# A change to a kernel

A Trainium2 kernel in raw Bass. Each change is traced through the code before it is run; then its result is given, and at the end why.

## The inputs

The reference program's inputs, by name, type and shape:

~~~text
x: float32 [8, 256, 512]
ctx_2048: float32 [8, 256, 512]
L0_xattn_Wq: float32 [512, 512]
L0_xattn_Wk: float32 [128, 512]
L0_xattn_Wv: float32 [128, 512]
L0_xattn_Wfc: float32 [512, 512]
L0_xattn_bfc: float32 [512]
L0_ffn_gate_weight: float32 [8, 512]
L0_ffn_gate_w: float32 [8, 352, 512]
L0_ffn_up_w: float32 [8, 352, 512]
L0_ffn_down_w: float32 [8, 512, 352]
L0_ffn_sh_gate_w: float32 [704, 512]
L0_ffn_sh_up_w: float32 [704, 512]
L0_ffn_sh_down_w: float32 [512, 704]
~~~

## The kernel

This version passes the check below. Parts that the changes do not touch are left out, as marked.

~~~python
from contextlib import ExitStack
import concourse.bass as bass
from concourse import mybir
F32 = mybir.dt.float32
BF16 = mybir.dt.bfloat16
I32 = mybir.dt.int32
F16 = mybir.dt.float16
ALU = mybir.AluOpType
ACT = mybir.ActivationFunctionType
AX = mybir.AxisListType
P = 128
D = 512
KD = D // P
# ... lines 14 to 33 left out
BLOCKS, BT = 4, 512
TPB = BT // P
KQ = 1 + KD
# ... lines 37 to 43 left out
UNITS = BLOCKS * KD
# ... lines 45 to 58 left out
def build(nc, x, ctxT, wqT, wkvT, wfcT, bfc, gwT, wgu, wdn, out):
    def dram(name, shape, dt=F32):
        return nc.dram_tensor(name, shape, dt, kind="Internal").ap()
    q_parts = dram("q_parts", (2, KD, BLOCKS, P, BT), F16)
    k_parts = dram("k_parts", (2, BLOCKS, P, BT), F16)
# ... lines 64 to 70 left out
    x_blocks = x.rearrange("(n a p) d -> n p a d", a=TPB, p=P)
# ... lines 72 to 74 left out
    with ExitStack() as ctx:
# ... lines 76 to 80 left out
        bank = [psum[:, i * 512:(i + 1) * 512] for i in range(8)]
# ... lines 82 to 104 left out
        v_res = [words(at + n * v_words, v_words).rearrange("p (a g c) -> p a g c", a=TPB, g=GROUPS) for n in range(BLOCKS)]
        at += BLOCKS * v_words
# ... lines 107 to 113 left out
        x_in = [words(at + s * TPB * D, TPB * D).rearrange("p (a d) -> p a d", a=TPB) for s in range(3)]
# ... lines 115 to 121 left out
        wq_sb = words(at, KD * D).rearrange("p (k n) -> p k n", k=KD)
# ... lines 123 to 125 left out
        wq_words = words(at, KD * D)
        wq16 = wq_words.bitcast(F16).rearrange("p (s k n) -> p s k n", s=2, k=KD)
# ... lines 128 to 178 left out
        inv_now = sb("inv_now", [P, 2, 2])
        stats = sb("stats", [P, TPB, 6])
        mv = sb("mv", [P, TPB, 2])
        var_e = sb("var_e", [P, TPB])
        std = sb("std", [P, TPB])
        rs_a = sb("rs_a", [P, TPB])
        rs_b = sb("rs_b", [P, TPB])
        rstd = sb("rstd", [P, TPB])
        attn_u = [row(i).rearrange("p (a n) -> p a n", a=TPB) for i in range(2)]
        o_raw = [rows[:, at:at + SEQ] for at in (2 * D, 2 * D + SEQ, 5 * D, 5 * D + SEQ)]
        def small(at, n):
            return rows[:, 3 * D + at:3 * D + at + n]
        mx = [small(s * NM, NM) for s in range(2)]
        o_rec = small(2 * NM, TPB * HPG).rearrange("p (a h) -> p a h", a=TPB)
        kq_max, kq_top = small(80, 5), small(96, 5)
        kq_all = [small(88 + s, 1)[0:1] for s in range(2)]
        kq_exp, kq_scale_i, kq_inv_i = small(104, 5).bitcast(I32), small(112, 5).bitcast(I32), small(120, 5).bitcast(I32)
        kq_scale, kq_inv, exp_scale = small(112, 5), small(120, 5), small(128, BLOCKS)
# ... lines 197 to 202 stand in the diff
              .rearrange("p (s t) -> p s t", s=2) for s in range(2)]
        MXT = 2 * P
        res_in, x2_sb, xn2_sb = [row(0), row(1)], [row(2), row(3)], [row(4), row(5)]
        lnT = [row(6), row(7)]
        xb_sb = lnT
        ln16 = [zero_row[:].bitcast(F16), ln16_sb[:].bitcast(F16)]
        w_max_rows = row(6)[0:NE + SH, 0:P]
        tok_in, xT, mid, late = [row(0), row(1)], [row(2), row(3)], [row(4), row(5)], [row(6), row(7)]
        slot_in = late
        first_xT = [a.bitcast(F16) for a in a_in]
        xT = [x.bitcast(F16) for x in xT]
        late_xT = [x.bitcast(F16) for x in tok_in]
        gather_1, gather_2, res_out = [[words((4 * j + q) * D, D) for q in range(4)] for j in range(3)]
        cmp_a = rows[:, 4 * D:6 * D]
        cmp_b = rows[:, 6 * D:8 * D]
        h_sb = [sb(f"h{i}", [P, FP]) for i in range(2)]
        hT = [sb(f"hT{i}", [P, 2, NF, P], F16) for i in range(2)]
        route = sb("route", [P, 3, TILES, NE])
# ... lines 221 to 249 left out
        w_q, w_fc = sem("w_q"), sem("w_fc")
# ... lines 251 to 258 left out
        x_ld = [sem(f"x_ld{s}") for s in range(3)]
# ... lines 260 to 264 left out
        part1, rest_done = sem("part1"), sem("rest_done")
        xT_high, ln_scales, ln_pool = sem("xT_high"), sem("ln_scales"), sem("ln_pool")
        wq_square, wq_high, wq_low = sem("wq_square"), sem("wq_high"), sem("wq_low")
        kq_max_done, kq_t, kq_all_done, kq_row_done, kq_tt, kq_read, kq_scaled = (
            sem("kq_max_done"), sem("kq_t"), sem("kq_all_done"), sem("kq_row_done"), sem("kq_tt"), sem("kq_read"), sem("kq_scaled"))
# ... lines 270 to 275 left out
        nm_in = [sem(f"nm_in{s}") for s in range(4)]
        st_ready, exp_done, pv_ready, pv_evac = sem("st_ready"), sem("exp_done"), sem("pv_ready"), sem("pv_evac")
        attn_done = sem("attn_done")
        attn_st = [sem(f"attn_st{s}") for s in range(2)]
        a_ld = [sem(f"a_ld{s}") for s in range(2)]
        r_ld = [sem(f"r_ld{s}") for s in range(2)]
        ota_ready, ota_evac, fc_ready, xb_done = sem("ota_ready"), sem("ota_evac"), sem("fc_ready"), sem("xb_done")
        xb_ld = [sem(f"xb_ld{s}") for s in range(2)]
        xb_st = [sem(f"xb_st{s}") for s in range(2)]
        x2_done, ln2_done = sem("x2_done"), sem("ln2_done")
        lnt_ready, lnt_evac, gate_ready, gate_evac = sem("lnt_ready"), sem("lnt_evac"), sem("gate_ready"), sem("gate_evac")
        x2_stored = [sem(f"x2_stored{s}") for s in range(2)]
        xn2_stored = [sem(f"xn2_stored{s}") for s in range(2)]
        lnt_stored = [sem(f"lnt_stored{s}") for s in range(2)]
        max_ld = [sem(f"max_ld{s}") for s in range(4)]
        half_max_done, w_max_done, w_max_t, w_max_b0, w_max_b, w_max_tt, scale_done = (
            sem("half_max_done"), sem("w_max_done"), sem("w_max_t"), sem("w_max_b0"), sem("w_max_b"), sem("w_max_tt"), sem("scale_done"))
        gu_ld = [sem(f"gu_ld{s}") for s in range(3)]
        gu_first, gu_scaled, gu_cut, gu_cut_v = sem("gu_first"), sem("gu_scaled"), sem("gu_cut"), sem("gu_cut_v")
# ... lines 295 to 300 stand in the diff
        base_st = [sem(f"base_st{s}") for s in range(2)]
        g_ready, u_ready, sil_done, h_done = sem("g_ready"), sem("u_ready"), sem("sil_done"), sem("h_done")
        ht_ready, ht_evac, dn_done, y_evac = sem("ht_ready"), sem("ht_evac"), sem("dn_done"), sem("y_evac")
        slot_ld = [sem(f"slot_ld{s}") for s in range(2)]
        xt_ready, xt_evac = sem("xt_ready"), sem("xt_evac")
        y_st = [sem(f"y_st{s}") for s in range(2)]
        lx_ld, LX_SEEN = c_ld, (16, 32)
# ... lines 308 to 314 stand in the diff
        HT_BANK, XT_BANK = 6, 7
        def shared_inv(c):
            return w_inv[:, NE + c:NE + c + 1]
        block = ctx.enter_context(nc.Block())
        @block.sync
        def _(sp):
            def load_ctx(n):
                s = n % 2
                if n >= 2:
                    sp.wait_ge(v_ready, n - 1)
                if n == 0:
                    for k in range(KD):
                        sp.dma_start(wkv_sb[:, k, :], wkvT[:, k, :]).then_inc(c_first[k], 16)
                        sp.dma_start(cxT[s][:, k, :], ctxT[n, :, k, :]).then_inc(c_first[k], 16)
                else:
                    sp.dma_start(cxT[s], ctxT[n]).then_inc(c_ld[s], 16)
            def load_x_block(n):
                if n >= 3:
                    sp.wait_ge(xT_ready, TPB * (n - 2))
                sp.dma_start(x_in[n % 3], x_blocks[n]).then_inc(x_ld[n % 3], 16)
            def load_half(h):
# ... lines 336 to 344 stand in the diff
            for h in range(2):
                load_half(h)
            load_x_block(2)
            for h in range(2, 4):
                load_half(h)
            def store_parts(n, l):
                sp.wait_ge(rest_done, KQ + KQ * n + l + 1)
                dst = k_parts[:, n] if l == 0 else q_parts[:, l - 1, n]
                par = (KQ * n + l) % 3
                sp.dma_start(dst.rearrange("s p t -> p s t"), parts[par]).then_inc(parts_st[par], 16)
            def load_ring(i):
                if i >= 3:
                    sp.wait_ge(dn_max_done, i - 2)
                sp.dma_start(dn_raw(i % 3), wdn[i]).then_inc(ring_ld[i % 3], 16)
            def load_down(e):
                if e < NE - 1:
                    sp.dma_start(dn_raw(e + 1), wdn[e]).then_inc(dn_ld_late if e in (5, 6) else dn_ld, 16)
                else:
# ... lines 363 to 377 left out
            for n in range(BLOCKS):
                if n + 2 < BLOCKS:
                    load_ctx(n + 2)
                if n == 1:
                    load_x_block(3)
                for l in range(KQ):
                    store_parts(n, l)
                    if KQ * n + l + 4 < CUTS:
                        load_half(KQ * n + l + 4)
                    if (n, l) in first_units:
                        if n == 1:
                            for b in range(3):
                                sp.wait_ge(parts_st[b], FREE + 16 * len(range(b, KQ, 3)))
                            sp.wait_ge(kones, 2 * 4)
                        load_unit(0, first_units[n, l])
            for b in range(3):
                sp.wait_ge(parts_st[b], FREE + 16 * len(range(b, BLOCKS * KQ, 3)))
            sp.wait_ge(kq_ready, KQ * BLOCKS)
            def nm_rows(v):
                sp.wait_ge(nm_done, v + 1)
                for part in range(2):
                    sp.dma_start(q_st[v % 4][STACK + part:STACK + part + SIDE + 1:SIDE].rearrange("a g h t -> a (g h t)"),
                                 nm[v % 2][:, part, :]).then_inc(nm_in[v % 4], 16)
# ... lines 401 to 536 left out
            def store_out(t, done, q):
                sp.wait_ge(out_done, done + 1)
                sp.dma_start(tile_of(out_tiles, t), gather_2[q]).then_inc(out_st[q], 16)
# ... lines 540 to 552 left out
            for q in range(4):
                sp.wait_ge(out_st[q], OUT_SEEN[q] + 16 * EARLY // 2)
        @block.gpsimd
        def _(pool):
# ... lines 557 to 574 left out
            for n in range(BLOCKS):
# ... lines 576 to 578 left out
            pool.wait_ge(v_ones, 2 * BLOCKS)
# ... lines 580 to 584 left out
            for n in range(2, BLOCKS):
                pool.wait_ge(ln_scales, n - 1)
                for a in range(TPB):
                    nc.gpsimd.tensor_scalar(x_in[n % 3][:, a, :], x_in[n % 3][:, a, :], mvs[n % 2][:, a, 0:1],
# ... lines 589 to 618 left out
            pool.wait_ge(kq_ready, KQ * BLOCKS)
            pool.wait_ge(scale_done, 1)
            for b in range(3):
                pool.wait_ge(parts_st[b], FREE + 16 * len(range(b, BLOCKS * KQ, 3)))
# ... lines 623 to 628 left out
            def add_bias(t):
                pool.wait_ge(xb_ld[t % 2], t // 2 * 16 + 16)
                nc.gpsimd.tensor_tensor(xb_sb[t % 2], xb_sb[t % 2], bfc_sb, ALU.add).then_inc(xb_done, 1)
# ... lines 632 to 675 left out
                    pool.wait_ge(xt_ready, m - 1)
                nc.gpsimd.indirect_dma_start(
                    out=slot_in[m % 2], out_offset=None, in_=xn2_rows,
                    in_offset=bass.IndirectOffsetOnAxis(ap=slot_tok[:, m:m + 1], axis=0)).then_inc(slot_ld[m % 2], 16)
            pool.wait_ge(toks_done, 1)
            for s in range(2):
                pool.wait_ge(xn2_stored[s], FREE + 16 * TILES // 2)
            for m in range(SLOTS):
                gather_slot(m)
            for s in range(2):
                pool.wait_ge(y_st[s], FREE + 16 * ((SLOTS + 1 - s) // 2))
            for q in range(2 * EARLY):
                t, buf = q // 2 + q % 2 * EARLY, q % 4
                if q >= 4:
                    pool.wait_ge(out_st[buf], OUT_SEEN[buf] + 16 * (q // 4))
                for to, idx in ((gather_1[buf], p1_i), (gather_2[buf], p2_i)):
                    nc.gpsimd.indirect_dma_start(
                        out=to, out_offset=None, in_=slot_y,
# ... lines 694 to 699 stand in the diff
            def cut_first(n, l):
                par, uses = (KQ * n + l) % 3, (KQ * n + l) // 3
                act.wait_ge(kq_ready, KQ * n + l + 1)
                if l == 0:
                    act.wait_ge(kq_scaled, n + 2)
                act.wait_ge(parts_st[par], FREE + 16 * uses)
                nc.scalar.activation(parts[par][:, 0, :], bank[Q_BANKS[n][l - 1] if l else 0], ACT.Copy,
                                     scale=(kq_scale[:, n:n + 1] if l == 0 else Q_CUT)).then_inc(part1, 1)
            def std_block(n):
                act.wait_ge(var_done, n + 1)
                nc.scalar.activation(std[:], var_e[:], ACT.Sqrt).then_inc(std_done, 1)
            def square_half(h):
                act.wait_ge(max_ld[h % 4], 16 * (h // 4 + 1))
                nc.scalar.activation(max_stage[h % 4], max_stage[h % 4], ACT.Square,
                                     accum_out=half_max[:, h:h + 1]).then_inc(half_max_done, 1)
            def neg_max_rows(v, s, par):
                act.wait_ge(nm_done, v + 1)
                for part in range(2):
                    act.dma_start(q_st[s][STACK + part:STACK + part + SIDE + 1:SIDE].rearrange("a g h t -> a (g h t)"),
                                  nm[par][:, part, :]).then_inc(nm_in[s], 16)
            def xT_first(n, a):
                act.wait_ge(xT_ready, n * TPB + a + 1)
                nc.scalar.activation(xnT[n % 2][:, 0, :, a * P:(a + 1) * P],
                                     bank[XT_BANKS[a]].rearrange("p (k t) -> p k t", k=KD), ACT.Copy,
                                     scale=X_SCALE).then_inc(xT_high, 1)
            def wq_first(m):
                cols = slice(m * P, (m + 1) * P)
                nc.scalar.activation(wq16[:, 0, :, cols], wq_sb[:, :, cols], ACT.Copy,
                                     scale=kq_scale[:, WQ:WQ + 1]).then_inc(wq_high, 1)
            def v_out(n):
                act.wait_ge(v_ready, n + 1)
                act.wait_ge(v_ones, 2 * n + 2)
                nc.scalar.copy(v_res[n][:, :, :, 0:HD],
# ... lines 733 to 749 stand in the diff
                        xT_first(n, a)
                v_out(n)
# ... lines 752 to 767 stand in the diff
            def attn_out(G):
                act.wait_ge(pv_ready, G + 1)
                if G >= 4:
                    act.wait_ge(ot_ready, G // 2 - 1)
                nc.scalar.copy(o_raw[G % 4], bank[6][:, 0:SEQ]).then_inc(pv_evac, 1)
            for G in range(UNITS * UG):
                n = G // (UG * KD)
                for f in range(FILLS):
                    kt, pair = f // 2, f % 2
                    act.wait_ge(st_ready, G * FILLS + (f + 1))
                    if f == 0 and G >= 2:
                        act.wait_ge(pv_ready, G - 1)
                    nc.scalar.activation(probs[G % 2][:, kt, pair * 512:(pair + 1) * 512], bank[4 + f % 2], ACT.Exp,
                                         scale=exp_scale[:, n:n + 1]).then_inc(exp_done, 1)
                if G > 0:
                    attn_out(G - 1)
            attn_out(UNITS * UG - 1)
            def ot_evac(t, s):
# ... lines 786 to 795 left out
            def std2(t):
                act.wait_ge(var_done, t + (BLOCKS + 1))
# ... lines 798 to 833 left out
            def square(w, par):
                act.wait_ge(h_raw, w + 1)
                nc.scalar.activation(bank[GU_BANKS[par][0]][:, 0:F], h_sb[par][:, 0:F], ACT.Square,
                                     accum_out=h_sum[:, par:par + 1]).then_inc(h_square, 1)
# ... lines 838 to 854 left out
                    act.wait_ge(dn_ld_last, FC_SEEN + 48)
                dn_first(e, [dn_raw(e + 1)] if e < NE - 1 else [zero_row[:], ln16_sb[:], dn_tail[:]])
            def unit(w, par, inv, between=None):
                ht_out(w - 1, 1 - par)
                silu(w, par, inv)
                if between is not None:
                    between()
                square(w, par)
                hidden_scale(w, par)
            gate_out(TILES - 3, 1)
            lnt_out(TILES - 2, 0, TILES // 2 - 1)
            silu(0, 0, shared_inv(0))
            gate_out(TILES - 2, 0)
            square(0, 0)
            hidden_scale(0, 0)
            lnt_out(TILES - 1, 1, TILES // 2 - 1)
            ht_out(0, 0)
            silu(1, 1, shared_inv(1))
# ... lines 873 to 879 stand in the diff
            for w in range(2, B0):
                unit(w, w % 2, shared_inv(w % 2), None if w < CUT_W else lambda: cut_down(w - CUT_W))
            with act.Fori(B0 // 2, C0 // 2) as i:
                for par in range(2):
                    unit(i * 2 + par, par, inv_now[:, par, 0:1])
            unit(C0 - 1, 0, inv_now[:, 0, 0:1])
            with act.Fori(C0 // 2, (TOTAL - 1) // 2) as i:
                for par in range(2):
                    unit(i * 2 + (par + 1), 1 - par, shared_inv(par))
            ht_out(TOTAL - 1, 0)
        @block.tensor
        def _(pe):
            def project_k(n):
                if n > 0:
                    pe.wait_ge(rest_done, n * KQ + 1)
                    pe.wait_ge(c_ld[n % 2], 16 * ((n + 1) // 2))
                for k in range(KD):
# ... lines 897 to 900 left out
            def project_v(n, a):
                for k in range(KD):
                    mm = nc.tensor.matmul(bank[5][:, a * P:(a + 1) * P], cxT[n % 2][:, k, a * P:(a + 1) * P],
                                          wkv_sb[:, k, P:2 * P], start=(k == 0), stop=(k == KD - 1))
                if a == TPB - 1:
                    mm.then_inc(v_ready, 1)
            def project_q(n, m, between=None):
                if n > 0:
                    pe.wait_ge(rest_done, n * KQ + Q_BANKS[n][m] + 1)
                else:
                    pe.wait_ge(wq_low, m + 1)
                if n == BLOCKS - 1 and m == KD - 1:
                    pe.wait_ge(rest_done, (n + 1) * KQ + 2)
                if n == BLOCKS - 1 and Q_BANKS[n][m] == 3:
# ... lines 915 to 925 left out
            def top_transpose(c, at):
                nc.tensor.transpose(at[0:1, 0:P], kq_max[:, c:c + 1], ident[:]).then_inc(kq_t, 1)
            def top_back(i, at):
                pe.wait_ge(kq_row_done, i + 1)
                nc.tensor.transpose(at[:, P:P + 1], kq_row[i % 2], ident[0:1, 0:1]).then_inc(kq_tt, 1)
# ... lines 931 to 943 left out
            def unit_ready(v, s, n):
                pe.wait_ge(st_ld[s], (n + 1) * (16 * 2 * SIDES * len(PARTS_Q)))
            def max_transpose(v, par, to):
                pe.wait_ge(max_done, v * (2 * UG) + 2 * UG)
                nc.tensor.transpose(bank[to][0:NM, MXT:MXT + P], mx[par], ident[:]).then_inc(mxt_ready, 1)
            def x_transpose(n, a):
                if n < 2:
                    pe.wait_ge(ln_done, n * TPB + a + 1)
                else:
                    pe.wait_ge(ln_pool, (n - 2) * TPB + a + 1)
                if n > 0 and a >= 2:
                    pe.wait_ge(rest_done, n * KQ + a)
                for k in range(KD):
                    tr = nc.tensor.transpose(bank[XT_BANKS[a]][:, k * P:(k + 1) * P],
                                             x_in[n % 3][:, a, k * P:(k + 1) * P], ident[:])
                tr.then_inc(xT_ready, 1)
            for n in range(BLOCKS):
# ... lines 961 to 978 stand in the diff
                        max_transpose(0, 0, to=3)
# ... lines 980 to 999 stand in the diff
                if G * FILLS + f >= 2:
                    pe.wait_ge(exp_done, G * FILLS + f - 1)
                lo, hi = SIDE * side, SIDE * side + ROWS
                nc.tensor.matmul(bank[4 + side].rearrange("p (h t) -> p h t", h=HH),
                                 k_st[s][lo:hi, g, b * SEQ + kt * P:b * SEQ + (kt + 1) * P],
                                 q_st[s][lo:hi, g, :, b * SEQ:(b + 1) * SEQ], start=True, stop=True,
                                 tile_position=(lo, 0)).then_inc(st_ready, 1)
            def pv_part(G, kt):
                u, j = G // UG, G % UG
                g, b = j // UB, j % UB
                pe.wait_ge(exp_done, G * FILLS + 2 * kt + 2)
                if kt == 0 and G > 0:
                    pe.wait_ge(pv_evac, G)
                v_now = v_res[u // KD][:, b * UB + kt, MG * (u % KD) + g, :]
                for c in range(HPG):
                    mm = nc.tensor.matmul(bank[6][VW * c:VW * (c + 1), 0:SEQ], v_now,
                                          probs[G % 2][:, kt, c * SEQ:(c + 1) * SEQ],
                                          start=(kt == 0), stop=(kt == 1), tile_position=(0, VW * c))
                if kt == 1:
                    mm.then_inc(pv_ready, 1)
            def pair_transpose(G):
                pe.wait_ge(pv_evac, G + 2)
                if G == 0:
                    pe.wait_ge(scale_done, 1)
                else:
                    pe.wait_ge(attn_done, G)
                if G % UG == 2:
                    pe.wait_ge(nm_done, min(G // UG + 3, UNITS))
                for b in range(UB):
                    for qt in range(2):
                        tr = nc.tensor.transpose(bank[7][:, (2 * b + qt) * P:(2 * b + qt + 1) * P],
                                                 o_raw[(G + b) % 4][:, qt * P:(qt + 1) * P], ident[:])
                tr.then_inc(ot_ready, 1)
            pe.wait_ge(rest_done, KQ * BLOCKS + 1)
            unit_ready(2, 2, 0)
# ... lines 1035 to 1041 stand in the diff
                u, j = G // UG, G % UG
                has_max, has_next = u + 2 < UNITS, u + 1 < UNITS
                score_fill(G, 2)
                if has_max and G > 0:
                    if j == 0:
                        unit_ready(u + 2, (u + 2) % 4, (u + 2) // 4)
                    max_fill(u + 2, (u + 2) % 4, j, 0)
                score_fill(G, 3)
                if G > 0:
                    pv_part(G - 1, 1)
                if j % 2 == 1 and G > 2:
# ... lines 1053 to 1059 stand in the diff
                        pe.wait_ge(rest_done, KQ * (BLOCKS + 1))
                    max_fill(u + 2, (u + 2) % 4, j, 1)
                if G + 1 < UNITS * UG:
                    score_fill(G + 1, 1)
                if j == 0 and has_next:
                    if G > 0:
                        pe.wait_ge(attn_done, G - 2)
                    max_transpose(u + 1, (u + 1) % 2, 7)
                pv_part(G, 0)
                if G == 1:
                    pe.wait_ge(w_max_done, 1)
                    pe.wait_ge(nm_done, 2)
                    nc.tensor.transpose(bank[7][0:NE + SH, 0:P], w_max[:], ident[:]).then_inc(w_max_t, 1)
                if G == 2:
                    pe.wait_ge(w_max_b, 1)
                    nc.tensor.transpose(bank[7][:, P:P + NE + SH], w_max_first,
                                        ident[0:NE + SH, 0:NE + SH]).then_inc(w_max_tt, 1)
            LAST = UNITS * UG - 1
# ... lines 1078 to 1289 left out
        def _(dve):
# ... lines 1291 to 1298 left out
            def newton(link, n, r):
# ... lines 1300 to 1306 left out
                link(nc.vector.tensor_scalar(b, b, -0.5, 1.5, ALU.mult, ALU.add))
# ... lines 1308 to 1311 left out
            dve.sem_inc(rest_done, KQ)
# ... lines 1313 to 1317 left out
            def norm_block(n):
                s = n % 3
                dve.wait_ge(x_ld[s], 16 * (n // 3 + 1))
                for a in range(TPB):
                    st = nc.vector.bn_stats(stats[:, a, :], x_in[s][:, a, :])
# ... lines 1323 to 1327 left out
                nc.vector.tensor_scalar(var_e[:], mean_var[:, :, 1], EPS, None, ALU.add).then_inc(var_done, 1)
# ... lines 1329 to 1333 left out
                for a in range(TPB):
                    nc.vector.tensor_scalar(x_in[s][:, a, :], x_in[s][:, a, :], mean_var[:, a, 0:1], scale[:, a:a + 1],
# ... lines 1336 to 1343 left out
            def k_top(n):
                dve.wait_ge(kq_ready, KQ * n + 1)
                nc.vector.tensor_reduce(kq_max[:, n:n + 1], bank[0], AX.X, ALU.max,
                                        apply_absolute_value=True).then_inc(kq_max_done, 1)
# ... lines 1348 to 1352 left out
            def top_scale(i, c, at):
                col = slice(c, c + 1)
                dve.wait_ge(kq_tt, i + 1)
                nc.vector.tensor_scalar(kq_top[:, col], at[:, P:P + 1], 2.0 ** -100, None, ALU.max).then_inc(kq_read, 1)
                dve.wait_ge(kq_read, i + 1)
                bits = kq_top[:, col].bitcast(I32)
                if c == WQ:
                    link(nc.vector.tensor_scalar(kq_exp[:, col], bits, 0.5, float(127 << 22), ALU.mult, ALU.add))
                    bits = kq_exp[:, col]
                link(nc.vector.tensor_scalar(kq_exp[:, col], bits, 0x7F800000, None, ALU.bitwise_and))
                top = TOP_EXP if c == WQ else K_TOP
                nc.vector.tensor_scalar(kq_scale_i[:, col], kq_exp[:, col], -1.0, float((2 * 127 + top) << 23), ALU.mult, ALU.add)
                link(nc.vector.tensor_scalar(kq_inv_i[:, col], kq_exp[:, col], float(top << 23), None, ALU.subtract))
                nc.vector.engine_nop().then_inc(kq_scaled, 1)
            def exp_factor(n):
                link(nc.vector.tensor_scalar(exp_scale[:, n:n + 1], kq_inv[:, n:n + 1], kq_inv[:, WQ:WQ + 1],
                                             SCALE / X_SCALE / Q_CUT, ALU.mult, ALU.mult))
            def cut_rest(n, l):
                par = (KQ * n + l) % 3
                dve.wait_ge(part1, n * KQ + l + 1)
                nc.vector.scalar_tensor_tensor(parts[par][:, 1, :], bank[Q_BANKS[n][l - 1] if l else 0], kq_scale[:, n:n + 1] if l == 0 else Q_CUT,
                                               parts[par][:, 0, :], ALU.mult, ALU.subtract).then_inc(rest_done, 1)
            def xT_rest(n, a):
                dve.wait_ge(xT_high, n * TPB + a + 1)
                here = slice(a * P, (a + 1) * P)
                nc.vector.scalar_tensor_tensor(xnT[n % 2][:, 1, :, here], bank[XT_BANKS[a]].rearrange("p (k t) -> p k t", k=KD),
                                               X_SCALE, xnT[n % 2][:, 0, :, here], ALU.mult, ALU.subtract).then_inc(xT_free, 1)
# ... lines 1380 to 1386 stand in the diff
                nc.vector.scalar_tensor_tensor(nm[par][:, 1, :], bank[at][0:NM, MXT:MXT + P], -1.0 / ONE, nm[par][:, 0, :],
                                               ALU.mult, ALU.subtract).then_inc(nm_done, 1)
            def wq_rest(m):
                cols = slice(m * P, (m + 1) * P)
                dve.wait_ge(wq_high, m + 1)
                nc.vector.scalar_tensor_tensor(wq16[:, 1, :, cols], wq_sb[:, :, cols], kq_scale[:, WQ:WQ + 1],
                                               wq16[:, 0, :, cols], ALU.mult, ALU.subtract).then_inc(wq_low, 1)
# ... lines 1394 to 1420 stand in the diff
                if n < 2:
                    norm_block(1 + n)
                for l in range(1, KQ):
                    if v >= 0:
                        reduce(v, v, l - 1, 0, (6, 6))
                        if l > 1:
                            cut_rest(n, l - 1)
                        reduce(v, v, l - 1, 1, (6, 6))
                    else:
                        cut_rest(n, l)
                    if n == 1 and l == 2:
                        norm_block(3)
                if v >= 0:
                    cut_rest(n, KQ - 1)
            links = first_link.count[0]
            def normalise(G):
                u, g = G // UG, G % UG // UB
# ... lines 1438 to 1451 left out
            assert CUTS == KQ * BLOCKS
            link = chain(links)
            def expert_scales():
                dve.wait_ge(w_max_tt, 1)
                link(nc.vector.tensor_scalar(w_max[:], bank[7][:, P:P + NE + SH], 2.0 ** -100, None, ALU.max))
                link(nc.vector.tensor_scalar(w_exp[:], w_max[:].bitcast(I32), 0.5, float(127 << 22), ALU.mult, ALU.add))
                link(nc.vector.tensor_scalar(w_exp[:], w_exp[:], 0x7F800000, None, ALU.bitwise_and))
                nc.vector.tensor_scalar(w_scale_i[:], w_exp[:], -1.0, float((2 * 127 + TOP_EXP) << 23), ALU.mult, ALU.add)
# ... lines 1460 to 1492 left out
            def residual_norm(t, s, n):
# ... lines 1494 to 1497 left out
                nc.vector.tensor_tensor(x2_sb[s], bank[2 + s][:], res_in[s], ALU.add).then_inc(x2_done, 1)
# ... lines 1499 to 1501 left out
                nc.vector.tensor_scalar(var_e[:, 0:1], mv[:, 0, 1:2], EPS, None, ALU.add).then_inc(var_done, 1)
                if not (isinstance(t, int) and t < 2):
                    cut_rows(t - 2, s)
                dve.wait_ge(std_done, t + (BLOCKS + 1))
# ... lines 1506 to 1509 left out
            def down_scales(link):
# ... lines 1511 to 1513 left out
                nc.vector.tensor_scalar(dn_scale_i[:], dn_exp[:], -1.0, float((2 * 127 + TOP_EXP) << 23), ALU.mult, ALU.add)
# ... lines 1515 to 1545 left out
            def hidden_factor(w, par):
                dve.wait_ge(h_square, w + 1)
                nc.vector.tensor_scalar(h_scale_i[:, par:par + 1], h_sum[:, par:par + 1].bitcast(I32), -0.5, ROOT_BITS,
                                        ALU.mult, ALU.add).then_inc(h_factor, 1)
# ... lines 1550 to 1559 left out
            def add_down(w, par, to):
                dve.wait_ge(dn_done, w + 1)
                dve.wait_ge(y_factor, w + 1)
                nc.vector.scalar_tensor_tensor(to, bank[Y_BANKS[par]][:], y_scale[:, par:par + 1], to,
                                               ALU.mult, ALU.add).then_inc(y_evac, 1)
            def shared_dn_inv(c):
                return dn_inv[:, NE + c:NE + c + 1]
            def softmax_in():
                dve.wait_ge(gate_evac, TILES)
                link(nc.vector.tensor_reduce(t_tile[:, 0, :], logits, AX.X, ALU.max))
                nc.vector.tensor_tensor(score, logits, bc(t_tile[:, 0, :], 2, NE), ALU.subtract).then_inc(soft_in, 1)
            def softmax_out():
                dve.wait_ge(soft_exp, 1)
                link(nc.vector.tensor_reduce(t_tile[:, 1, :], score, AX.X, ALU.add))
# ... lines 1574 to 1585 left out
            def rank_groups():
                link(nc.vector.tensor_tensor(equal, equal, bc(lower[:, 0:GR, 0:GR], 1, TILES), ALU.mult))
                link(nc.vector.tensor_tensor(before, before, equal, ALU.add))
                link(nc.vector.tensor_reduce(grank[:], before, AX.X, ALU.add))
            def mask_groups():
# ... lines 1591 to 1594 left out
                link(nc.vector.tensor_scalar(reverse[:], iota_f[:, 0:NE], -1.0, float(NE), ALU.mult, ALU.add))
# ... lines 1596 to 1602 left out
            def without_first():
                link(nc.vector.scalar_tensor_tensor(pos, run_a[:], -2.0, score, ALU.mult, ALU.add))
            def selected():
                nc.vector.tensor_tensor(sel[:], run_a[:], run_b[:], ALU.add).then_inc(sel_done, 1)
                dve.wait_ge(sel_done, 1)
                link(nc.vector.tensor_tensor(wsel[:], score, sel[:], ALU.mult))
            def running_sums():
# ... lines 1610 to 1614 left out
                while d < TILES:
                    nc.vector.tensor_copy(dst[:, 0:d, :], src[:, 0:d, :])
                    link(nc.vector.tensor_tensor(dst[:, d:, :], src[:, d:, :], src[:, 0:TILES - d, :], ALU.add))
                    src, dst, d = dst, src, 2 * d
                return src, tot, pre
            def expert_tiles(src):
# ... lines 1621 to 1623 left out
                link(nc.vector.tensor_reduce(cnt[:, 0, :], full, AX.X, ALU.add))
                link(nc.vector.tensor_copy(cnt[:, 1, :], cnt[:, 0, :]))
            def expert_starts():
                a, b, d = 1, 2, 1
                while d < NE:
                    nc.vector.tensor_copy(cnt[:, b, 0:d], cnt[:, a, 0:d])
                    link(nc.vector.tensor_tensor(cnt[:, b, d:], cnt[:, a, d:], cnt[:, a, 0:NE - d], ALU.add))
# ... lines 1631 to 1634 left out
            def place(src, tot, pre):
                link(nc.vector.tensor_tensor(pos, src[:], tot, ALU.subtract))
                link(nc.vector.tensor_tensor(pos, pos, pre, ALU.add))
                link(nc.vector.tensor_tensor(pos, pos, bc(cnt[:, 3, :], 1, TILES), ALU.add))
                link(nc.vector.tensor_tensor(pos, pos, sel[:], ALU.mult))
            def place_pairs():
                nc.vector.tensor_reduce(t_tile[:, 0, :], pos, AX.X, ALU.max)
                link(nc.vector.tensor_reduce(t_tile[:, 1, :], pos, AX.X, ALU.add))
# ... lines 1643 to 1646 left out
            def token_weights():
                link(nc.vector.tensor_tensor(run_a[:], run_a[:], wsel[:], ALU.mult))
                nc.vector.tensor_reduce(w1[:], run_a[:], AX.X, ALU.add)
                link(nc.vector.tensor_tensor(run_b[:], wsel[:], run_a[:], ALU.subtract))
                link(nc.vector.tensor_reduce(w2[:], run_b[:], AX.X, ALU.add))
            cmp_e = tile_cmp[:].rearrange("p (m e) -> p m e", e=NE)
            def slot_ends(tile_ends):
                ends = bc(tile_ends, 1, SLOTS + 1)
                link(nc.vector.tensor_tensor(cmp_e, bc(iota_f[:], 2, NE), ends, ALU.is_ge))
                link(nc.vector.tensor_reduce(slot_e[:, 0, :], cmp_e, AX.X, ALU.add))
# ... lines 1657 to 1663 left out
            def slot_scales(which):
                link(nc.vector.tensor_reduce(inv_slot[:, :, which], picked, AX.X, ALU.add))
# ... lines 1666 to 1825 left out
            def early_out(m, q, n, base_):
# ... lines 1827 to 1829 left out
                dve_link(nc.vector.scalar_tensor_tensor(res_out[q], gather_1[q], w1[:, bass.ds(m, 1)], res_out[q],
                                                        ALU.mult, ALU.add))
                nc.vector.scalar_tensor_tensor(gather_2[q], gather_2[q], w2[:, bass.ds(m, 1)], res_out[q],
                                               ALU.mult, ALU.add).then_inc(out_done, 1)
# ... lines 1834 to 1839 left out
            def late_out(m, q, n, base_):
# ... lines 1841 to 1843 left out
                dve_link(nc.vector.scalar_tensor_tensor(res_out[q], gather_1[q], w1[:, bass.ds(m + EARLY, 1)],
                                                        res_out[q], ALU.mult, ALU.add))
                nc.vector.scalar_tensor_tensor(gather_2[q], gather_2[q], w2[:, bass.ds(m + EARLY, 1)], res_out[q],
                                               ALU.mult, ALU.add).then_inc(out_done, 1)
# ... lines 1848 to 1885 left out
def _inputs(x, ctx, Wq, Wk, Wv, Wfc, bfc, gate, gate_w, up_w, down_w, sh_gate, sh_up, sh_down):
# ... lines 1887 to 1893 left out
    ctxT = np.ascontiguousarray(ctx.reshape(T, D).T.reshape(KD, P, BLOCKS, BT).transpose(2, 1, 0, 3))
# ... lines 1895 to 1902 left out
    return {
        "x": np.ascontiguousarray(x.reshape(T, D)), "ctxT": ctxT, "wqT": contraction_first(sides_first(Wq)),
# ... lines 1905 to 1923 left out
~~~

## The check

Each version is built for the chip and then run in the instruction-level simulator with its race detector on. The run must end, and the outputs must be finite and agree with the reference within bounds. A version can fail by a data race, a semaphore race, a deadlock, NaN or inf, wrong values, a read of memory that it has not written, or a refusal by the build. The simulator fills memory that was never written with NaN and refuses most reads of bytes that still belong to an earlier tile.

## Change 1, to the kernel above

~~~diff
--- before.py
+++ after.py
@@ -197,6 +197,7 @@
         kq_row = [small(136 + s * P, P)[0:1] for s in range(2)]
         mvs = [mv[:], small(400, 2 * TPB).rearrange("p (a c) -> p a c", c=2)]
         rstds, warm = [rstd[:], small(408, TPB)], small(416, TPB)
+        wq_squares = small(420, 2)
         WQ = BLOCKS
         w_max_first = small(136 + P, P)[0:NE + SH]
         nm = [rows[0:NM, 4 * D + s * P:4 * D + (s + 1) * P].bitcast(F16)
@@ -295,6 +296,8 @@
         ln16_done, xt_first = sem("ln16_done"), sem("xt_first")
         soft_in, soft_exp, sel_done, pre_ready, slots_done, offs_done = (
             sem("soft_in"), sem("soft_exp"), sem("sel_done"), sem("pre_ready"), sem("slots_done"), sem("offs_done"))
+        wq_ld, NM_SEEN = nm_in[0:2], (16, 16, 0, 0)
+        wq_squared, SOFT_SEEN = soft_in, 2
         iotas, hot_ready, table_ready, toks_done = sem("iotas"), sem("hot_ready"), sem("table_ready"), sem("toks_done")
         dn_ld_last, FC_SEEN = w_fc, 48
         x2_ld, sx_ld, MAX_SEEN = max_ld[0:2], max_ld[2:4], 16 * CUTS // 4
@@ -308,7 +311,7 @@
         cx2_ld, CX2_SEEN = c_first, 32
         gat_ld = [sem(f"gat_ld{q}") for q in range(4)]
         out_done = sem("out_done")
-        out_st, OUT_SEEN = x_ld + [w_q], (32, 16, 16, 16)
+        out_st, OUT_SEEN = x_ld + [w_q], (32, 16, 16, 0)
         B0, C0 = PA, PA + PB
         GU_BANKS = [(0, 1), (2, 3)]
         Y_BANKS = [4, 5]
@@ -336,9 +339,9 @@
                 if h >= 4:
                     sp.wait_ge(half_max_done, h - 3)
                 sp.dma_start(max_stage[h % 4], wgu[h // 2, :, h % 2 * HALF:(h % 2 + 1) * HALF]).then_inc(max_ld[h % 4], 16)
-            load_x_block(0)
             load_ctx(0)
-            sp.dma_start(wq_sb, wqT).then_inc(w_q, 16)
+            for s in range(2):
+                sp.dma_start(wq_sb[:, 2 * s:2 * s + 2, :], wqT[:, 2 * s:2 * s + 2, :]).then_inc(wq_ld[s], 16)
             sp.wait_ge(c_first[KD - 1], 32)
             load_x_block(1)
             load_ctx(1)
@@ -694,6 +697,7 @@
                         in_offset=bass.IndirectOffsetOnAxis(ap=idx[:, t:t + 1], axis=0)).then_inc(gat_ld[buf], 16)
         @block.scalar
         def _(act):
+            act.dma_start(x_in[0], x_blocks[0]).then_inc(x_ld[0], 16)
             for stored in parts_st + lnt_stored:
                 act.sem_inc(stored, FREE)
             act.wait_ge(consts, 2)
@@ -733,17 +737,22 @@
                                bank[5].rearrange("p (a g c) -> p a g c", a=TPB, g=GROUPS)).then_inc(v_free, 1)
             nc.scalar.activation(warm, ident[:, 0:TPB], ACT.Sqrt)
             std_block(0)
-            act.wait_ge(w_q, 16)
-            nc.scalar.activation(wq_words, wq_sb.rearrange("p k n -> p (k n)"), ACT.Square,
-                                 accum_out=kq_max[:, WQ:WQ + 1]).then_inc(wq_square, 1)
+            def wq_square_part(s):
+                act.wait_ge(wq_ld[s], 16)
+                nc.scalar.activation(wq_words[:, 2 * s * D:2 * (s + 1) * D], wq_sb[:, 2 * s:2 * s + 2, :].rearrange("p k n -> p (k n)"),
+                                     ACT.Square, accum_out=wq_squares[:, s:s + 1]).then_inc(wq_squared, 1)
+            SQUARES = ((1, 1, 1, 1, 0), (2, 1, 1, 1, 0), (2, 2, 1, 1, 0), (2, 1, 1, 1, 0))
+            h = 0
             for n in range(BLOCKS):
                 if n == 0:
-                    xT_first(0, 0)
+                    wq_square_part(0)
+                    for a in range(2):
+                        xT_first(0, a)
+                    wq_square_part(1)
+                    for a in range(2, TPB):
+                        xT_first(0, a)
                     act.wait_ge(kq_scaled, 1)
-                    wq_first(0)
-                    for a in range(1, TPB):
-                        xT_first(0, a)
-                    for m in range(1, KD):
+                    for m in range(KD):
                         wq_first(m)
                 else:
                     for a in range(TPB):
@@ -752,16 +761,16 @@
                 cut_first(n, 0)
                 if n == BLOCKS - 1:
                     neg_max_rows(0, 0, 0)
+                for i in range(SQUARES[n][0]):
+                    square_half(h)
+                    h += 1
                 if n < 2:
                     std_block(1 + n)
-                square_half(KQ * n)
                 for l in range(1, KQ):
                     cut_first(n, l)
-                    if n < BLOCKS - 1:
-                        square_half(KQ * n + l)
-                    elif l < KQ - 1:
-                        for h in ((16, 17), (18,), (19,))[l - 1]:
-                            square_half(h)
+                    for i in range(SQUARES[n][l]):
+                        square_half(h)
+                        h += 1
                     if n == 1 and l == 2:
                         std_block(3)
                         nc.scalar.activation(warm, ident[:, 0:TPB], ACT.Exp)
@@ -873,7 +882,7 @@
             gate_out(TILES - 1, 1)
             square(1, 1)
             hidden_scale(1, 1)
-            act.wait_ge(soft_in, 1)
+            act.wait_ge(soft_in, 1 + SOFT_SEEN)
             nc.scalar.activation(score, score, ACT.Exp).then_inc(soft_exp, 1)
             TOTAL = PA + PB + PC
             assert TOTAL % 2 == 1 and B0 % 2 == 0 and C0 % 2 == 1
@@ -961,18 +970,18 @@
                 last = n == BLOCKS - 1
                 project_k(n)
                 if n == 0:
-                    for a in range(3):
-                        project_v(n, a)
+                    for a in range(TPB):
+                        x_transpose(0, a)
+                    project_v(0, 0)
+                    project_v(0, 1)
                     pe.wait_ge(consts, 2)
                     pe.wait_ge(wq_square, 1)
                     top_transpose(WQ, bank[3])
+                    project_v(0, 2)
+                    top_back(0, bank[3])
                     pe.wait_ge(kq_max_done, 1)
                     top_transpose(0, bank[4])
-                    project_v(n, 3)
-                    top_back(0, bank[3])
-                    top_back(1, bank[4])
-                    for a in range(TPB):
-                        x_transpose(n, a)
+                    project_v(0, 3)
                 else:
                     if last:
                         pe.wait_ge(rest_done, n * KQ + 4)
@@ -980,20 +989,22 @@
                     for a in range(TPB):
                         x_transpose(n, a)
                     pe.wait_ge(v_free, n + 1)
+                    pe.wait_ge(rest_done, n * KQ + KQ)
+                    pe.wait_ge(kq_max_done, n + 1)
+                    top_transpose(n, bank[4])
                     project_v(n, 0)
                     project_v(n, 1)
-                    pe.wait_ge(kq_max_done, n + 1)
-                    pe.wait_ge(rest_done, n * KQ + KQ)
-                    top_transpose(n, bank[4])
+                    top_back(n + 1, bank[4])
                     project_v(n, 2)
                     project_v(n, 3)
-                    top_back(n + 1, bank[4])
                 pe.wait_ge(xT_free, (n + 1) * TPB)
                 v = n - 2
                 if v >= 0:
                     unit_ready(v, v, 0)
                 for m in range(KD):
                     project_q(n, m, between=(lambda qt: max_fill(v, v, m, qt, (6, 6))) if v >= 0 else None)
+                    if n == 0 and m == 0:
+                        top_back(1, bank[4])
             def score_fill(G, f):
                 u, j = G // UG, G % UG
                 s, g, b, kt, side = u % 4, j // UB, j % UB, f // 2, f % 2
@@ -1035,7 +1046,7 @@
             max_fill(2, 2, 0, 0)
             pe.wait_ge(rest_done, KQ * BLOCKS + 4)
             pe.wait_ge(v_free, BLOCKS + 1)
-            pe.wait_ge(nm_in[0], 32)
+            pe.wait_ge(nm_in[0], 32 + NM_SEEN[0])
             for f in range(2):
                 score_fill(0, f)
             for G in range(UNITS * UG):
@@ -1053,7 +1064,7 @@
                     pair_transpose(G - 3)
                 if G + 1 < UNITS * UG:
                     if j == UG - 1:
-                        pe.wait_ge(nm_in[(u + 1) % 4], (u + 1) // 4 * 32 + 32)
+                        pe.wait_ge(nm_in[(u + 1) % 4], (u + 1) // 4 * 32 + 32 + NM_SEEN[(u + 1) % 4])
                     score_fill(G + 1, 0)
                 if has_max:
                     if G == 0:
@@ -1380,7 +1391,7 @@
             def neg_max_part(v, par, at=7):
                 dve.wait_ge(mxt_ready, v + 1)
                 if v >= 2:
-                    dve.wait_ge(nm_in[(v - 2) % 4], (v - 2) // 4 * 32 + 32)
+                    dve.wait_ge(nm_in[(v - 2) % 4], (v - 2) // 4 * 32 + 32 + NM_SEEN[(v - 2) % 4])
                 nc.vector.tensor_scalar(nm[par][:, 0, :], bank[at][0:NM, MXT:MXT + P], -1.0 / ONE, None,
                                         ALU.mult).then_inc(nm_first, 1)
                 dve.wait_ge(nm_first, v + 1)
@@ -1394,27 +1405,33 @@
             norm_block(0)
             for n in range(BLOCKS):
                 v = n - 2
-                k_top(n)
                 if n == 0:
+                    k_top(0)
+                    for a in range(2):
+                        xT_rest(0, a)
+                    dve.wait_ge(wq_squared, 2)
+                    nc.vector.tensor_tensor(kq_max[:, WQ:WQ + 1], wq_squares[:, 0:1], wq_squares[:, 1:2],
+                                            ALU.add).then_inc(wq_square, 1)
                     top_of_all(0, bank[3])
+                    xT_rest(0, 2)
+                    top_scale(0, WQ, bank[3])
+                    xT_rest(0, 3)
+                    wq_rest(0)
                     top_of_all(1, bank[4])
-                    top_scale(0, WQ, bank[3])
+                    wq_rest(1)
                     top_scale(1, 0, bank[4])
                     exp_factor(0)
-                    xT_rest(0, 0)
-                    wq_rest(0)
-                    for a in range(1, TPB):
-                        xT_rest(0, a)
-                    wq_rest(1)
                     cut_rest(0, 0)
                     wq_rest(2)
                     wq_rest(3)
                 else:
+                    k_top(n)
                     if n == BLOCKS - 1:
                         neg_max_part(0, 0, at=3)
-                    for a in range(TPB):
+                    for a in range(3):
                         xT_rest(n, a)
                     top_of_all(n + 1, bank[4])
+                    xT_rest(n, 3)
                     top_scale(n + 1, n, bank[4])
                     exp_factor(n)
                     cut_rest(n, 0)
~~~

### Trace

1. Hunks in order.
- `wq_squares = small(420, 2)` is new.
- `wq_ld = nm_in[0:2]`, `NM_SEEN (16,16,0,0)`, and `wq_squared = soft_in` with 2 seen.
- `OUT_SEEN[3]` goes from 16 to 0 (`w_q`).
- sync: the block 0 x load leaves; the wq load splits in two on `wq_ld[s]`.
- scalar: takes the x block 0 DMA on `x_ld[0]`.
- scalar: the square of wq is in two parts, `wq_first` moves behind all `xT_first`, and `SQUARES` reschedules `square_half`. The softmax wait becomes 3.
- tensor: block 0 transposes x before the scale chain, with `top_back(1)` after `project_q(0, 0)`. Later blocks move `top_transpose`/`top_back`.
- tensor and vector: `nm_in` waits are raised by `NM_SEEN`.
- vector: a new add into `kq_max[:, WQ]`; `xT_rest`, `wq_rest` and top steps are interleaved anew.

2. Space of `wq_squares`. Neighbours in the small row: `kq_row` 136..391, `mvs` 400..407, `rstds` 408..411, `warm` 416..419. The new pair takes 420..421, below 512. Scalar writes both columns by `accum_out` before `wq_squared` reaches 2; vector reads only after `dve.wait_ge(wq_squared, 2)`. The operands are [P,1] SBUF, legal on vector.

3. wq loads. Each DMA covers `[:, 2s:2s+2, :]`, 1024 words per partition. The scalar part s waits `nm_in[s] >= 16` and reads exactly that half. Output `wq_words[:, 1024s:1024(s+1)]` overlaps `wq16`, which `wq_first` writes later. That is behind `kq_scaled >= 1`, which follows both squares through vector and tensor. `wq_rest` follows `wq_high`, so its write is ordered too.

4. Could an `nm_in` wait be met by the wrong increments? `nm_in[0]`: 16 from wq, then 32 from unit 0 makes 48; tensor waits 32+16 = 48. For unit 4 the wait is 32+32+16 = 80, and the total is 80. `nm_in[1]`: G=3 waits 48. `nm_in[2]` is unchanged at 32. Vector's `neg_max_part(2)` waits 48, for v=6 it waits `nm_in[0]` 80, for v=7 `nm_in[1]` 80. The first unit's increments come after `nm_done`, which is downstream of scalar's 16-waits. No early wait is ambiguous.

5. `soft_in`: two scalar increments, then one vector increment from `softmax_in`; scalar waits 3. Vector waited for 2 long before it adds its own. `w_q` has no load left, and its only printed early waiter is removed, so `OUT_SEEN[3] = 0` agrees with out_st counts. `wq_square` still rises once, now from vector.

6. x block 0. Scalar adds 16 to `x_ld[0]`; `norm_block(0)` waits 16. Block 3 adds 16 after `xT_ready >= 4`, which follows that norm. The total is 32, as `OUT_SEEN[0]` has it. The DMA is the first write of `x_in[0]` and waits on nothing that it needs.

7. Does tensor read `ident` before it is built? `x_transpose(0, a)` now precedes `pe.wait_ge(consts, 2)`. It waits `ln_done >= a+1` from vector's norm, whose rstd comes from `std`, written by scalar's `std_block(0)` with `std_done`. Scalar passed `act.wait_ge(consts, 2)` before that. The vector-side wait is in lines left out, but the norm consumes std. The chain consts → scalar → vector → tensor orders the read.

8. Block 0 cycle test.
- Tensor: project_k, four transposes, v 0 and 1, then waits `wq_square`.
- Vector: k_top(0) on bank 0, xT_rest 0 and 1 need xT_high 2. Scalar gives these after part 0 of the square, then does part 1, so `wq_squared` is 2. Vector adds; tensor transposes WQ into bank 3 (kq_t 1).
- `top_of_all(0)` gives kq_row_done 1; tensor does top_back(0), kq_tt 1; vector, after xT_rest(0,2) (xT_high 3), runs top_scale, so kq_scaled is 1.
- Scalar has issued all xT_first and runs wq_first(0). Vector: xT_rest 3, wq_rest(0), so wq_low is 1 and xT_free is 4.
- `top_of_all(1)` needs kq_t 2: tensor issued it after kq_max_done 1. Tensor runs project_q(0,0) on wq_low 1, then top_back(1), so kq_tt is 2. Vector passes wq_rest(1) and top_scale(1), kq_scaled 2.
- Scalar's cut_first(0,0) waits exactly 2; v_out needs project_v(0,3), already issued. No cycle.

9. Banks in block 0. The waits `n*KQ + Q_BANKS[n][m] + 1` imply that l=b sits in bank b for blocks 0 to 2, so project_q(0,0) is in bank 1, not 4, and top_back(1) does not hit it. project_q(0,2) in bank 3 waits wq_low 3, after top_scale(0); project_q(0,3) in bank 4 waits wq_low 4, after top_scale(1). XT banks: a=2,3 are 1 and 2 by the same reasoning, guarded by xT_free. The old order transposed x while vector could still read banks 3 and 4, so those are not XT banks. The Trainium skill's PSUM page makes any two engines in one bank and quadrant a collision; every printed handover here has a semaphore.

10. Later blocks, n=1. top_transpose waits rest_done 10, meaning cut (0,4) has left bank 4. Its kq_t is 3, which top_of_all(2) presumably takes. Vector reaches it after xT_rest(1,2), and tensor transposed all four x tiles first. top_back(2) waits kq_row_done 3, so vector's read of bank 4 is over. For n=3 the same pattern gives kq_t 5 and row 5. v_out(n) follows xT_first, and needs v tiles only after top_back; no cycle.

11. `SQUARES` sums: 4+5+6+5 = 20 = CUTS, so h runs 0..3, 4..8, 9..14, 15..19. Load h needs store index h-4. At index 5: h 4,5 need stores 0,1. At index 11: h 11,12 need 7,8. At index 15: h 15,16 need 11,12. At index 18: h 19 needs 15. Each such cut was issued earlier, and load h's half_max_done h-3 is earlier too. load_unit's body is left out, but it sits after load_half of each step and concerns finished parts. `std_block(1)` behind one square only delays.

12. Values: squares summed in halves give the same sum but for rounding, and only its exponent is used. Forecast: a pass. The riskiest access is tensor's early `ident` read, closed by `act.wait_ge(consts, 2)` ahead of `std_block(0)`; next is top_back(1) behind project_q(0,0), closed by wq_rest(0) preceding top_scale(1).

Verdict before the run: it passes the check (chance of passing: 87 in 100).

### Result

The version passed the check.

## Why change 1 passed

A near version deadlocked:

~~~text
DeadlockException: Deadlock detected!
simulate(): machine quiescent with 7 timeline(s) still parked — deadlock:
  Core 0: PE waits for SP, SP waits for DVE, DVE waits for PE.
  The program has branches, so an instruction said to be still to come may never run.
  Core 0: PE is stuck at I-3508 (EventSemaphore, just before kernel.py:1014): nm_in2 (Sem170) is 32 and must be >= 48. SP I-283 (DMACopy, kernel.py:402) would add 16, but comes 45 instructions after I-229, where SP is stuck; 5 more instructions would add to it.
[cut]
~~~

From that version to this one:

~~~diff
--- before.py
+++ after.py
@@ -297,5 +297,5 @@
         soft_in, soft_exp, sel_done, pre_ready, slots_done, offs_done = (
             sem("soft_in"), sem("soft_exp"), sem("sel_done"), sem("pre_ready"), sem("slots_done"), sem("offs_done"))
-        wq_ld, NM_SEEN = nm_in, 16
+        wq_ld, NM_SEEN = nm_in[0:2], (16, 16, 0, 0)
         wq_squared, SOFT_SEEN = soft_in, 2
         iotas, hot_ready, table_ready, toks_done = sem("iotas"), sem("hot_ready"), sem("table_ready"), sem("toks_done")
@@ -1047,5 +1047,5 @@
             pe.wait_ge(rest_done, KQ * BLOCKS + 4)
             pe.wait_ge(v_free, BLOCKS + 1)
-            pe.wait_ge(nm_in[0], 32 + NM_SEEN)
+            pe.wait_ge(nm_in[0], 32 + NM_SEEN[0])
             for f in range(2):
                 score_fill(0, f)
@@ -1065,5 +1065,5 @@
                 if G + 1 < UNITS * UG:
                     if j == UG - 1:
-                        pe.wait_ge(nm_in[(u + 1) % 4], (u + 1) // 4 * 32 + (32 + NM_SEEN))
+                        pe.wait_ge(nm_in[(u + 1) % 4], (u + 1) // 4 * 32 + 32 + NM_SEEN[(u + 1) % 4])
                     score_fill(G + 1, 0)
                 if has_max:
@@ -1392,5 +1392,5 @@
                 dve.wait_ge(mxt_ready, v + 1)
                 if v >= 2:
-                    dve.wait_ge(nm_in[(v - 2) % 4], (v - 2) // 4 * 32 + (32 + NM_SEEN))
+                    dve.wait_ge(nm_in[(v - 2) % 4], (v - 2) // 4 * 32 + 32 + NM_SEEN[(v - 2) % 4])
                 nc.vector.tensor_scalar(nm[par][:, 0, :], bank[at][0:NM, MXT:MXT + P], -1.0 / ONE, None,
                                         ALU.mult).then_inc(nm_first, 1)
~~~

The easiest place to break is the reuse of `nm_in` for the two halves of wq. `for s in range(2)` adds 16 to `wq_ld[0]` and `wq_ld[1]` only, while unit v puts two DMAs of 16 on `nm_in[v % 4]`. After their first units the four semaphores stand at 48, 48, 32 and 32. `NM_SEEN = (16, 16, 0, 0)` matches this, so unit 2 is awaited at 32.

The near version added a flat 16 to every wait. For unit 2 it asked 0 + 32 + 16 = 48 of a semaphore that held 32. Its message shows exactly that: `nm_in2` is 32 and must be >= 48. The wait is likely the one before `score_fill(G + 1, 0)` with u = 1. The next increments of `nm_in[2]` belong to unit 6. The DMA that the message offers sits 45 instructions past SP's own stuck point; SP waits for DVE, and DVE waits for PE, which closes the cycle. On `nm_in[0]` and `nm_in[1]` the flat 16 was right.

The deciding rule comes from the code and the message: a wait may ask only for increments that can arrive before it.

The new block 0 order also holds: tensor issues `project_v(0, 3)` before anything that needs `kq_scaled` 2, and `wq_rest(0)` precedes the vector steps that need `top_back(1)`.

The trace in hindsight. The forecast was right. Step 4 decided it: it gives `nm_in[0]` 48, `nm_in[1]` 48 and leaves `nm_in[2]` at 32, the value that the near version missed. Recounted, its 80 for unit 4 is 16 + 32 + 32, and the square counts 4 + 5 + 6 + 5 make 20. Step 7 rests partly on the left-out vector wait for `std_done`, step 9 infers `Q_BANKS` and `XT_BANKS` from waits, and step 10 says "presumably" of the left-out `top_of_all` body. In the simulator the pass settles those doubts about `ident`, banks 3 and 4 and the `kq_t` order; it settles nothing about the chip.

To carry over. When an added load borrows members of a semaphore list, count the increments of each member and check every later wait, indexed by the same member, against that member's own count.
